# A change to a kernel

A Trainium2 kernel in raw Bass. Each change is traced through the code before it is run; then its result is given, and at the end why.

## The inputs

From the reference program:

~~~python
kernel_name = 'mk_xattn_ffn_d1_seqx_r8_465f9f'
~~~

The reference program's inputs, by name, type and shape:

~~~text
x: float32 [32, 64, 512]
ctx_4096: float32 [32, 64, 512]
L0_xattn_Wq: float32 [512, 4096]
L0_xattn_bq: float32 [4096]
L0_xattn_Wkv: float32 [512, 2048]
L0_xattn_bkv: float32 [2048]
L0_xattn_Wo: float32 [4096, 512]
L0_xattn_bo: float32 [512]
L0_ffn_router_w: float32 [8, 512]
L0_ffn_router_b: float32 [8]
L0_ffn_A: float32 [8, 16, 512]
L0_ffn_Bm: float32 [8, 512, 16]
~~~

## The kernel

This version passes the check below. Parts that the changes do not touch are left out, as marked.

~~~python
from contextlib import ExitStack
from itertools import count
import concourse.bass as bass
import concourse.mybir as mybir
F32 = mybir.dt.float32
F32R = mybir.dt.float32r
ACT = mybir.ActivationFunctionType
ALU = mybir.AluOpType
AX = mybir.AxisListType.X
P = 128
B, L, D = 32, 64, 512
NH, NKV, HD = 32, 8, 128
G = NH // NKV
KC = D // P
TOK = B * L
TILES = TOK // P
UTOK = 512
UNITS = TOK // UTOK
NU = NKV * UNITS
UB = UTOK // L
UT = UTOK // P
HP = G // 2
KVH = D // HD
CHUNKS = 2 * NKV // KVH // 2
PARTS = 2
PTILES = TILES // PARTS
STEPS = PARTS * CHUNKS
E, R = 8, 16
ER = E * R
FN = ER + E
ETILES = 8
EBATCHES = TILES // ETILES
ATT_SCALE = 1.0 / float(HD) ** 0.5
LN_EPS = 1e-5
LORA_SCALE = 8.0 / R
SKIP = -3.0e38
SLOTS = 3
LN_STEPS = 10
UNIT_TASKS = G + UT
def parse(line):
    return [(w.rstrip("0123456789"), int(w[1:])) if w[-1].isdigit() else (w,) for w in line.split()]
TENSOR_TAIL = parse(
    "A router f0 PV f1 Bm f2 W0 f3 D0 f4 D1 f5 D2 f6 D3 f7 D4 D5 D6 D7 W1 W2 W3 f8 f9 H0 D8 f10 D9 f11 e0 e1 D10 "
    "D11 e2 f12 e3 D12 f13 e4 D13 f14 e5 D14 f15 e6 D15 e7 H1 e8 e9 e10 e11 e12 e13 e14 e15")
VECTOR_TAIL = parse(
    "PV A router f0 n2 O f1 n3 Bm f2 n4 W0 f3 n5 f4 n6 f5 n7 f6 n8 f7 n9 R0 W1 G0 f8 n10 f9 n11 W2 H0 W3 f10 f11 "
    "e0 e1 S12 n12 n13 e2 f12 n14 e3 f13 n15 e4 f14 e5 f15 e6 e7 R1 G1 H1 e8 e9 e10 e11 e12 e13 e14 e15")
SCALAR_TAIL = parse("PV A router f0 O f1 Bm f2 f3 f4 f5 f6 f7 G0 f8 f9 H0 f10 f11 f12 f13 f14 f15 G1 H1")
def start_order():
    order = [("c", 0), ("c", 1), ("c", 2), ("c", 3)]
    for j in range(STEPS):
        part, chunk = j // CHUNKS, j % CHUNKS
        for t in range(PTILES):
            order.append(("V", j, t))
            if j == 0 and t == 0:
                order.append(("bias",))
            if chunk == 0 and t < 4:
                order.append(("c", part * PTILES + 4 + t))
            if t >= 4:
                order.append(("x", 4 * j + t - 4))
        for b in range(PTILES // 4):
            for k in range(KVH):
                order.append(("K", j, b, k))
                if b == 1 and chunk == CHUNKS - 1 and part + 1 < PARTS:
                    order.append(("c", (part + 1) * PTILES + k))
    return order
def start_vector_order(order):
    after = {}
    for j in range(STEPS):
        after["V", j, 1] = [("S", 4 * j)]
        first = ("c", j // CHUNKS * PTILES + 7) if j % CHUNKS == 0 else ("V", j, 3)
        after[first] = [("n", 4 * j), ("n", 4 * j + 1)]
        after["x", 4 * j] = [("n", 4 * j + 2)]
        after["x", 4 * j + 1] = [("n", 4 * j + 3)]
    steps = []
    for name in order:
        steps += [name] + after.get(name, [])
    return steps
def build(nc, x, ctx_in, wq, bq, wkv, bkv, wo, bo, router_w, router_b, A, Bm, out, keys_dram, values_dram):
    ctx = ExitStack()
    with ctx:
        def sb(name, shape, dt=F32):
            return ctx.enter_context(nc.sbuf_tensor(name, shape, dt))
        def sem(name):
            return ctx.enter_context(nc.semaphore(name))
# ... lines 86 to 95 left out
        rb_bc = sb("rb_bc", [P, E])
# ... lines 97 to 99 left out
        xT_h, xT_l = sb("xT_h", [P, KC, TOK], F32R), sb("xT_l", [P, KC, TOK], F32R)
# ... lines 101 to 105 left out
        oT_h, oT_l = sb("oT_h", [P, G, UTOK], F32R), sb("oT_l", [P, G, UTOK], F32R)
        cT = [tuple(q.rearrange("p b h l -> p (b h l)").rearrange("p (c n) -> p c n", c=KC) for q in (qT_h, qT_l)),
              (oT_h, oT_l)]
        (fw_h, bm_h), (fw_l, bm_l) = (
            (m[:, 0:KC * FN].rearrange("p (c n) -> p c n", c=KC), m[:, KC * FN:KC * FN + D])
            for m in (q.rearrange("p b h l -> p (b h l)") for q in (qT_h, qT_l)))
# ... lines 112 to 120 left out
        lg, lg2, sel1, sel2, mark = (
            s_mem[:, 2 * D + i * ETILES * E:2 * D + (i + 1) * ETILES * E].rearrange("p (t e) -> p t e", e=E)
            for i in range(5))
        m1, m2, top, diff, gate1, gate2 = (
            s_mem[:, 2 * D + 5 * ETILES * E + i * ETILES:2 * D + 5 * ETILES * E + (i + 1) * ETILES] for i in range(6))
        low_or_x = sb("low_or_x", [P, 2 * D])
        s_lo = low_or_x.rearrange("p (n l) -> p n l", l=L)
        xn = low_or_x.rearrange("p (t d) -> p t d", d=D)
        row_max = sb("row_max", [P, UB * HP])
        row_sum = sb("row_sum", [P, UB * HP])
        row_inv = sb("row_inv", [P, UB * HP])
        pT = sb("pT", [P, UB, HP, P], F32R)
        stats = sb("stats", [P, TILES, 6])
        mean, apart = sb("mean", [P, TILES]), sb("apart", [P, 4])
        rstd = sb("rstd", [P, TILES])
        exponent = sb("exponent", [P, 4])
        hwT_h, hwT_l = (o.rearrange("p h n -> p (h n)")[:, 0:ETILES * P] for o in (oT_h, oT_l))
        ring = ctx.enter_context(nc.psum_tensor("ring", [P, 2, 512], F32))
        att = ctx.enter_context(nc.psum_tensor("att", [P, 4, 512], F32))
        turn = ctx.enter_context(nc.psum_tensor("turn", [P, 2, 512], F32))
        att_s = att.rearrange("p n (b k l) -> p (n b) k l", k=2, l=L)
        att_o = att.rearrange("p n (b h l) -> p n b h l", b=2, h=G)
        att_f = att.rearrange("p n (t f) -> p (n t) f", t=2)
        bias_loaded, small_loaded, bc_loaded = sem("bias_loaded"), sem("small_loaded"), sem("bc_loaded")
        ident_cleared, ident_ready, const_ready = sem("ident_cleared"), sem("ident_ready"), sem("const_ready")
        w_loaded, wo_loaded, k_loaded, v_loaded = sem("w_loaded"), sem("wo_loaded"), sem("k_loaded"), sem("v_loaded")
        x_loaded = [sem(f"x_loaded{t}") for t in range(TILES)]
        c_loaded = [sem(f"c_loaded{t}") for t in range(PTILES)]
        kv_stored = [sem(f"kv_stored{t}") for t in range(SLOTS)]
        out_stored = sem("out_stored")
        ring_filled, tile_filled, scores_filled = sem("ring_filled"), sem("tile_filled"), sem("scores_filled")
        p_turned, o_filled = sem("p_turned"), sem("o_filled")
        experts_filled, hw_turned = sem("experts_filled"), sem("hw_turned")
        small_high, x_high, q_high, k_high = sem("small_high"), sem("x_high"), sem("q_high"), sem("k_high")
        s_lo_copied, exp_done = sem("s_lo_copied"), sem("exp_done")
        v_high, p_high, o_high = sem("v_high"), sem("p_high"), sem("o_high")
        w_high, wo_high = sem("w_high"), sem("wo_high")
        gate_exp, hw_high = sem("gate_exp"), sem("hw_high")
        ring_emptied, tile_emptied = sem("ring_emptied"), sem("tile_emptied")
        s_added, max_done = sem("s_added"), sem("max_done")
        sum_done, inv_done = sem("sum_done"), sem("inv_done")
        p_low, o_low, hw_low = sem("p_low"), sem("o_low"), sem("hw_low")
        ln_step, xn_ready, router_step, hw_ready = sem("ln_step"), sem("xn_ready"), sem("router_step"), sem("hw_ready")
# ... lines 164 to 166 left out
        START = start_order()
        ring_start = [name for name in START if name[0] not in ("c", "x")]
        ring_tail = [name for name in TENSOR_TAIL if name[0] in ("A", "router", "Bm", "W", "e")]
        pos = {name: n for n, name in enumerate(ring_start)}
        FIRST_UNIT = len(ring_start)
        TAIL_TASKS = FIRST_UNIT + G + UNIT_TASKS * (NU - 1)
        pos.update({name: TAIL_TASKS + n for n, name in enumerate(ring_tail)})
        def q_task(u, h):
            return FIRST_UNIT + h if isinstance(u, int) and u == 0 else FIRST_UNIT + G + UNIT_TASKS * (u - 1) + h
        def out_task(u, i):
            return FIRST_UNIT + G + UNIT_TASKS * (u - 1) + G + i
        def q_slot(u, h):
            return (FIRST_UNIT + h) % 2
        def out_slot(i):
            return out_task(1, i) % 2
        tile_no = {name: n for n, name in enumerate(name for name in START + TENSOR_TAIL if name[0] in "cxf")}
        norm_order = [name for name in START + TENSOR_TAIL if name[0] in "xf"]
        norm_no = {name: n for n, name in enumerate(norm_order)}
        batches = [("x", t) for t in range(0, TILES, 4)] + [("f", t) for t in range(0, TILES, 4)]
        kv_order = [name for name in START if name[0] in "KV"]
        kv_no = {name: m for m, name in enumerate(kv_order)}
        kv_value = []
        for m, name in enumerate(kv_order):
            kv_value.append((kv_value[m - SLOTS] if m >= SLOTS else 0) + (32 if name[0] == "V" else 16))
        def turned_tile(name):
            kind, t = name
            if kind != "c":
                return xT_h[:, :, t * P:(t + 1) * P], xT_l[:, :, t * P:(t + 1) * P]
            return tuple(part[:, :, (t % 4) * P:(t % 4 + 1) * P] for part in cT[t % PTILES // 4])
        block = ctx.enter_context(nc.Block())
        @block.sync
        def _(sp):
            def load_w(step, src, col):
                if not isinstance(step, int) or step > 0:
                    sp.wait_ge(wo_low, step * KC)
                sp.dma_start(raw[:], src[:, :, bass.ds(col, D)]).then_inc(w_loaded, 16)
            def load_wo(step, src):
                sp.wait_ge(w_low, step * KC + KC)
                sp.dma_start(raw[:], src).then_inc(wo_loaded, 16)
            def load_c(t):
                if t >= PTILES:
                    sp.wait_ge(tile_filled, tile_no["c", t - PTILES] + 1)
                sp.dma_start(c_stage[:, t % PTILES, :], c_rows[t * P:(t + 1) * P, :]).then_inc(c_loaded[t % PTILES], 16)
            def load_x(t):
                sp.dma_start(y[:, t, :], x_rows[t * P:(t + 1) * P, :]).then_inc(x_loaded[t], 16)
            def store_kv(name):
                m = kv_no[name]
                sp.wait_ge(ring_emptied, pos[name] + 1)
                part, chunk = name[1] // CHUNKS, name[1] % CHUNKS
                if name[0] == "V":
                    for i in range(2):
                        sp.dma_start(values_v[:, chunk * KVH:(chunk + 1) * KVH, 2 * (part * PTILES + name[2]) + i, :],
                                     kv_stage[i * L:(i + 1) * L, m % SLOTS, :].rearrange("p (g d) -> p g d", d=HD)
                                     ).then_inc(kv_stored[m % SLOTS], 16)
                else:
                    r0, c0 = (chunk * KVH + name[3]) * HD, (part * (PTILES // 4) + name[2]) * UTOK
                    sp.dma_start(keys_dram[r0:r0 + HD, c0:c0 + UTOK], kv_stage[:, m % SLOTS, :]).then_inc(kv_stored[m % SLOTS], 16)
            def values_weights(step):
                load_w(step, wkv_v, NKV * HD + step % CHUNKS * D)
# ... lines 226 to 234 left out
            for t in range(4):
                load_x(t)
            sp.dma_start(bo_bc, bo.rearrange("(a d) -> a d", a=1).broadcast_to([P, D])).then_inc(bc_loaded, 16)
            sp.dma_start(rb_bc[:], router_b.rearrange("(a d) -> a d", a=1).broadcast_to([P, E])).then_inc(bc_loaded, 16)
            for name in START:
                if name[0] in "KV":
                    if name[0] == "V" and name[2] == 0:
                        load_wo(name[1], wkv_v[:, :, name[1] % CHUNKS * D:(name[1] % CHUNKS + 1) * D])
                    if name == ("V", 0, 0):
                        sp.wait_ge(ring_filled, pos["bias",] + 1)
                        for t in range(4, TILES - PTILES):
                            load_x(t)
# ... lines 247 to 257 left out
                if name in (("K", 1, 1, 3), ("V", 2, 4)):
                    last = 11 if name[0] == "K" else 15
                    sp.wait_ge(tile_filled, tile_no["c", last] + 1)
                    for t in range(last - 3, last + 1):
                        load_x(t)
            def unit(g, T, first):
                step, u = STEPS + g, g * UNITS + T
                if first:
                    sp.wait_ge(resid_ready, TILES)
                    m = kv_no["K", 0, 0, 0]
                    sp.wait_ge(kv_stored[m % SLOTS], kv_value[m])
# ... lines 269 to 277 left out
                if T == 2 and isinstance(g, int) and g == NKV - 1:
# ... lines 279 to 281 left out
                    for c in range(KC):
                        sp.dma_start(bm_rows.rearrange("p (c e r) -> p c e r", c=KC, e=E)[:, c],
                                     Bm[:, c * P:(c + 1) * P, :].rearrange("e p r -> p e r")).then_inc(small_loaded, 16)
                elif T == 2:
                    load_w(step + 1, wq_v, (g + 1) * (G * HD))
                if first:
                    sp.wait_ge(ring_emptied, pos["V", STEPS - 1, PTILES - 1] + 1)
                    for m in range(SLOTS):
                        m += kv_no["V", 0, 3]
# ... lines 291 to 304 left out
            for t in range(TILES):
                sp.wait_ge(ring_emptied, pos["e", t] + 1)
                sp.dma_start(out_rows[t * P:(t + 1) * P, :], y[:, t, :]).then_inc(out_stored, 16)
            sp.wait_ge(out_stored, 16 * TILES)
        @block.gpsimd
        def _(pool):
# ... lines 311 to 318 left out
            pool.wait_ge(const_ready, 2)
            def low(dst, src, high_part):
                return nc.gpsimd.tensor_tensor(dst, src, high_part.bitcast(F32), ALU.subtract)
            def split_w(step, c):
                pool.wait_ge(w_high, step * KC + c + 1)
                low(w_l[:, c, :], raw[:, c, :], w_h[:, c, :]).then_inc(w_low, 1)
            def split_wo(step):
                for c in range(KC):
                    pool.wait_ge(wo_high, step * KC + c + 1)
                    low(wo_l[:, c, :], raw[:, c, :], wo_h[:, c, :]).then_inc(wo_low, 1)
            def shift(u, c):
                blocks = slice(c * UB, (c + 1) * UB)
                pool.wait_ge(max_done, u * 2 + c + 1)
                nc.gpsimd.tensor_tensor(s[:, blocks, :], s[:, blocks, :],
                                        row_max[:, blocks].unsqueeze(2).broadcast_to([P, UB, L]),
                                        ALU.subtract).then_inc(shifted, 1)
            def normalise(u, c):
                blocks = slice(c * UB, (c + 1) * UB)
                pool.wait_ge(inv_done, u * 2 + c + 1)
                nc.gpsimd.tensor_tensor(s[:, blocks, :], s[:, blocks, :],
                                        row_inv[:, blocks].unsqueeze(2).broadcast_to([P, UB, L]),
                                        ALU.mult).then_inc(probs_ready, 1)
            def root(kind, t0):
                pool.wait_ge(var_ready, batches.index((kind, t0)) + 1)
                nc.gpsimd.tensor_tensor(rstd[:, t0:t0 + 4], rstd[:, t0:t0 + 4], exponent[:],
                                        ALU.pow).then_inc(rstd_ready, 1)
            def unit(g, T, first):
# ... lines 346 to 349 left out
                pool.wait_ge(k_high, u + 1)
                low(kT[:, 1], k_raw[:], kT[:, 0]).then_inc(k_low, 1)
                pool.wait_ge(v_high, u + 1)
                low(v_l[:], v_raw[:], v_h[:]).then_inc(v_low, 1)
                if last_group and T >= 2:
                    root("f", 4 * (T - 2))
# ... lines 356 to 366 left out
            for j in range(STEPS):
# ... lines 368 to 371 left out
                for t in range(4 * j, 4 * j + 4):
                    pool.wait_ge(xn_ready, norm_no["x", t] + 1)
                    nc.gpsimd.tensor_tensor(y[:, t, :], y[:, t, :], bo_bc, ALU.add).then_inc(resid_ready, 1)
                for c in range(KC):
                    split_w(j + 1, c)
# ... lines 377 to 387 left out
        def _(act):
            def high(dst, src, bias_ap=None):
                if bias_ap is None:
                    return nc.scalar.activation(dst, src, ACT.Copy)
                return nc.scalar.activation(dst, src, ACT.Identity, bias=bias_ap)
            def split_w(step, c):
                if c == 0:
                    act.wait_ge(w_loaded, step * 16 + 16)
                high(w_h[:, c, :], raw[:, c, :]).then_inc(w_high, 1)
            def split_wo(step):
                act.wait_ge(wo_loaded, step * 16 + 16)
                for c in range(KC):
                    high(wo_h[:, c, :], raw[:, c, :]).then_inc(wo_high, 1)
            def tile_high(name):
                n = tile_no[name]
                act.wait_ge(tile_filled, n + 1)
                high(turned_tile(name)[0], turn[:, n % 2, :].rearrange("p (c n) -> p c n", c=KC)).then_inc(x_high, 1)
            def query_high(u, h):
                act.wait_ge(ring_filled, q_task(u, h) + 1)
                high(qT_h[:, :, h, :], ring[:, q_slot(u, h), :].rearrange("p (b l) -> p b l", l=L),
                     g_bias[:, h:h + 1]).then_inc(q_high, 1)
            def probs_high(u):
                for c in range(2):
                    act.wait_ge(p_turned, u * 2 - 1 + c)
                    t_c = turn[:, c, :].rearrange("p (b q) -> p b q", q=P)
                    high(pT[0:L, 4 * c:4 * c + 4, 0, :], t_c[0:L])
                    high(pT[L:P, 4 * c:4 * c + 4, 1, :], t_c[L:P]).then_inc(p_high, 1)
            def outputs_high(u):
                for j in range(4):
                    act.wait_ge(o_filled, u * 4 - 3 + j)
                    high(oT_h.rearrange("p h (n b l) -> p n b h l", b=2, l=L)[:, j], att_o[:, j]).then_inc(o_high, 1)
            def unit(g, T, first):
                step, u = STEPS + g, g * UNITS + T
# ... lines 421 to 424 left out
                if T == 0:
                    act.wait_ge(bias_ready, g + 1)
                query_high(u, 0)
                if T == 1:
                    if not second:
                        act.wait_ge(ring_filled, out_task(u - 1, UT - 1) + 1)
                    split_wo(step)
                if second:
# ... lines 433 to 436 left out
                if not second:
                    query_high(u, 1)
                act.wait_ge(k_loaded, u * 16 + 16)
                high(kT[:, 0], k_raw[:]).then_inc(k_high, 1)
                query_high(u, 2)
                act.wait_ge(v_loaded, u * 32 + 32)
                high(v_h[:], v_raw[:]).then_inc(v_high, 1)
                query_high(u, 3)
                for c in range(2):
                    act.wait_ge(scores_filled, u * 4 + 2 * c + 2)
                    blocks = slice(c * UB, (c + 1) * UB)
                    act.copy(s_lo[:, blocks, :], att_s[:, blocks, 1, :]).then_inc(s_lo_copied, 1)
                for c in range(2):
                    blocks = slice(c * UB, (c + 1) * UB)
                    act.wait_ge(shifted, u * 2 + c + 1)
                    nc.scalar.activation(s[:, blocks, :], s[:, blocks, :], ACT.Exp, scale=ATT_SCALE).then_inc(exp_done, 1)
                    if T == UNITS - 1 and not last_group:
                        split_w(step + 1, 2 * c)
                        split_w(step + 1, 2 * c + 1)
            for name in START:
# ... lines 457 to 462 left out
                elif name[0] == "V" and name[2] == 2:
                    if name[1] > 0:
                        act.wait_ge(ring_filled, pos["K", name[1] - 1, 1, KVH - 1] + 1)
                    split_wo(name[1])
                elif name[0] == "K" and name[2:] == (0, 0):
                    act.wait_ge(ring_filled, n)
                    for c in range(KC):
                        split_w(name[1] + 1, c)
# ... lines 471 to 478 left out
            for name in SCALAR_TAIL:
# ... lines 480 to 486 left out
                elif kind == "A":
                    act.wait_ge(ring_filled, n + 1)
                    high(fw_h[:, :, 0:ER], ring[:, n % 2, :].rearrange("p (c n) -> p c n", c=KC)).then_inc(small_high, 1)
                elif kind == "router":
                    act.wait_ge(ring_filled, n + 1)
                    high(fw_h[:, :, ER:FN], ring[:, n % 2, 0:KC * E].rearrange("p (c n) -> p c n", c=KC)).then_inc(small_high, 1)
                elif kind == "Bm":
                    act.wait_ge(ring_filled, n + 1)
                    high(bm_h, ring[:, n % 2, :]).then_inc(small_high, 1)
                elif kind == "G":
                    act.wait_ge(gate_diff, name[1] + 1)
                    nc.scalar.activation(diff, diff, ACT.Exp).then_inc(gate_exp, 1)
                else:
                    for c in range(2):
                        act.wait_ge(hw_turned, name[1] * 2 + c + 1)
                        if name[1] > 0:
                            act.wait_ge(ring_filled, pos["e", name[1] * ETILES - 1] + 1)
                        high(hwT_h[:, c * 512:(c + 1) * 512], turn[:, c, :]).then_inc(hw_high, 1)
        @block.vector
        def _(dve):
            def low(dst, src, high_part):
                return nc.vector.tensor_tensor(dst, src, high_part.bitcast(F32), ALU.subtract)
            def tile_low(name):
                hi, lo = turned_tile(name)
                n = tile_no[name]
                dve.wait_ge(x_high, n + 1)
                low(lo, turn[:, n % 2, :].rearrange("p (c n) -> p c n", c=KC), hi).then_inc(tile_emptied, 1)
            def keys_or_values(name):
                m, n = kv_no[name], pos[name]
                if m == 0:
                    dve.wait_ge(bias_loaded, 48)
                if m >= SLOTS:
                    dve.wait_ge(kv_stored[m % SLOTS], kv_value[m - SLOTS])
                dve.wait_ge(ring_filled, n + 1)
                chunk = name[1] % CHUNKS
                if name[0] == "V":
# ... lines 523 to 529 left out
            def ln_stats(kind, t0):
                for t in range(t0, t0 + 4):
                    tile_stats(kind, t)
                ln_combine(kind, t0)
            def tile_stats(kind, t):
                t0 = t // 4 * 4
                if kind == "f":
                    last = pos["W", 3] if t0 == TILES - 4 else out_task((NKV - 1) * UNITS + t0 // UT + 1, UT - 1)
                    dve.wait_ge(ring_emptied, last - 3 + t % 4 + 1)
                else:
                    dve.wait_ge(x_loaded[t], 16)
                nc.vector.bn_stats(stats[:, t, :], y[:, t, :]).then_inc(ln_step, 1)
            def ln_combine(kind, t0):
# ... lines 543 to 545 left out
                sq_e, sq_o = stats[:, four, 2], stats[:, four, 5]
                nc.vector.tensor_tensor(mean[:, four], mean_e, mean_o, ALU.add).then_inc(ln_step, 1)
                nc.vector.tensor_tensor(apart[:], mean_e, mean_o, ALU.subtract).then_inc(ln_step, 1)
                nc.vector.tensor_tensor(rstd[:, four], sq_e, sq_o, ALU.add).then_inc(ln_step, 1)
                dve.wait_ge(ln_step, done + 7)
                nc.vector.tensor_scalar(mean[:, four], mean[:, four], 0.5, None, ALU.mult).then_inc(ln_step, 1)
                nc.vector.tensor_tensor(apart[:], apart[:], apart[:], ALU.mult).then_inc(ln_step, 1)
                nc.vector.tensor_scalar(rstd[:, four], rstd[:, four], 1.0 / D, LN_EPS, ALU.mult,
                                        ALU.add).then_inc(ln_step, 1)
                dve.wait_ge(ln_step, done + 10)
                nc.vector.scalar_tensor_tensor(out=rstd[:, four], in0=apart[:], scalar=0.25, in1=rstd[:, four],
                                               op0=ALU.mult, op1=ALU.add).then_inc(var_ready, 1)
            def ln_tile(kind, t):
                n = norm_no[kind, t]
                if t % 4 == 0:
                    dve.wait_ge(rstd_ready, batches.index((kind, t)) + 1)
                if n >= 2:
                    dve.wait_ge(tile_filled, tile_no[norm_order[n - 2]] + 1)
                nc.vector.tensor_scalar(xn[:, n % 2, :], y[:, t, :], mean[:, t:t + 1], rstd[:, t:t + 1],
                                        ALU.subtract, ALU.mult).then_inc(xn_ready, 1)
            def s_max(u, c):
                blocks = slice(c * UB, (c + 1) * UB)
                dve.wait_ge(s_lo_copied, u * 2 + c + 1)
                nc.vector.tensor_tensor(s[:, blocks, :], att_s[:, blocks, 0, :], s_lo[:, blocks, :], ALU.add).then_inc(s_added, 1)
                dve.wait_ge(s_added, u * 2 + c + 1)
                nc.vector.tensor_reduce(row_max[:, blocks], s[:, blocks, :], AX, ALU.max).then_inc(max_done, 1)
            def s_sum(u, c):
                blocks = slice(c * UB, (c + 1) * UB)
                dve.wait_ge(exp_done, u * 2 + c + 1)
                nc.vector.tensor_reduce(row_sum[:, blocks], s[:, blocks, :], AX, ALU.add).then_inc(sum_done, 1)
                dve.wait_ge(sum_done, u * 2 + c + 1)
                nc.vector.reciprocal(row_inv[:, blocks], row_sum[:, blocks]).then_inc(inv_done, 1)
            def add_to_y(n, slot, t):
                dve.wait_ge(ring_filled, n + 1)
                nc.vector.tensor_tensor(y[:, t, :], ring[:, slot, :], y[:, t, :], ALU.add).then_inc(ring_emptied, 1)
            def query_low(u, h):
                dve.wait_ge(q_high, u * G + h + 1)
                nc.vector.scalar_tensor_tensor(
                    out=qT_l[:, :, h, :], in0=ring[:, q_slot(u, h), :].rearrange("p (b l) -> p b l", l=L),
                    scalar=g_bias[:, h:h + 1], in1=qT_h[:, :, h, :].bitcast(F32),
                    op0=ALU.add, op1=ALU.subtract).then_inc(ring_emptied, 1)
            def probs_low(u):
                for c in range(2):
                    dve.wait_ge(p_high, u * 2 - 1 + c)
                    t_c = turn[:, c, :].rearrange("p (b q) -> p b q", q=P)
                    b_c = slice(4 * c, 4 * c + 4)
                    low(pT[L:P, b_c, 0, :], t_c[0:L], pT[0:L, b_c, 0, :])
                    low(pT[0:L, b_c, 1, :], t_c[L:P], pT[L:P, b_c, 1, :]).then_inc(p_low, 1)
            def outputs_low(u):
                for j in range(4):
                    dve.wait_ge(o_high, u * 4 - 3 + j)
                    oh, ol = (o.rearrange("p h (n b l) -> p n b h l", b=2, l=L)[:, j] for o in (oT_h, oT_l))
                    low(ol, att_o[:, j], oh).then_inc(o_low, 1)
            def unit(g, T, first):
                u, T_prev = g * UNITS + T, (T + UNITS - 1) % UNITS
                def add_out(i):
                    if not first:
                        add_to_y(out_task(u, i), out_slot(i), T_prev * UT + i)
# ... lines 604 to 610 left out
                if second:
                    dve.wait_ge(resid_ready, TILES)
                    probs_low(u)
                    query_low(u, 1)
# ... lines 615 to 640 left out
                if last:
                    tile_stats("f", TILES - 5)
                    ln_combine("f", TILES - 8)
            steps = count(1)
            def chain(ins):
                ins.then_inc(router_step, 1)
                dve.wait_ge(router_step, next(steps))
            def over(v):
                return v.unsqueeze(2).broadcast_to([P, ETILES, E])
            def first_max(values, peak, sel):
                chain(nc.vector.tensor_reduce(peak, values, AX, ALU.max))
                chain(nc.vector.tensor_tensor(mark, values, over(peak), ALU.is_ge))
                chain(nc.vector.tensor_tensor(mark, mark, rev[:].unsqueeze(1).broadcast_to([P, ETILES, E]), ALU.mult))
                chain(nc.vector.tensor_reduce(top, mark, AX, ALU.max))
                chain(nc.vector.tensor_tensor(sel, mark, over(top), ALU.is_equal))
            def router_choice(batch):
                dve.wait_ge(experts_filled, (batch + 1) * ETILES)
                chain(nc.vector.tensor_tensor(lg, att_f[:, :, ER:FN], rb_bc[:].unsqueeze(1).broadcast_to([P, ETILES, E]), ALU.add))
                first_max(lg, m1, sel1)
                chain(nc.vector.scalar_tensor_tensor(out=lg2, in0=sel1, scalar=SKIP, in1=lg, op0=ALU.mult, op1=ALU.add))
                first_max(lg2, m2, sel2)
                nc.vector.tensor_tensor(diff, m2, m1, ALU.subtract).then_inc(gate_diff, 1)
            def router_gates(batch):
                dve.wait_ge(gate_exp, batch + 1)
                chain(nc.vector.tensor_scalar(top, diff, 1.0, 1.0 / LORA_SCALE, ALU.add, ALU.mult))
                chain(nc.vector.reciprocal(gate1, top))
                chain(nc.vector.tensor_tensor(gate2, gate1, diff, ALU.mult))
                chain(nc.vector.tensor_tensor(sel1, sel1, over(gate1), ALU.mult))
                chain(nc.vector.tensor_tensor(sel2, sel2, over(gate2), ALU.mult))
                chain(nc.vector.tensor_tensor(sel1, sel1, sel2, ALU.add))
                for c in range(2):
                    if batch > 0:
                        dve.wait_ge(hw_turned, 2 * batch)
                    ts = slice(4 * c, 4 * c + 4)
                    nc.vector.tensor_tensor(hw[:, ts, :].rearrange("p t (e r) -> p t e r", e=E),
                                            att_f[:, ts, 0:ER].rearrange("p t (e r) -> p t e r", e=E),
                                            sel1[:, ts, :].unsqueeze(3).broadcast_to([P, 4, E, R]),
                                            ALU.mult).then_inc(hw_ready, 1)
            def hw_lows(batch):
                for c in range(2):
                    dve.wait_ge(hw_high, batch * 2 + c + 1)
                    low(hwT_l[:, c * 512:(c + 1) * 512], turn[:, c, :], hwT_h[:, c * 512:(c + 1) * 512]).then_inc(hw_low, 1)
            dve.wait_ge(const_ready, 2)
            for name in start_vector_order(START):
                kind, n = name[0], pos.get(name)
                if kind == "bias":
                    dve.wait_ge(ring_filled, n + 1)
                    nc.vector.tensor_copy(bias[:], ring[:, n % 2, 0:NH + NKV]).then_inc(ring_emptied, 1)
                    dve.wait_ge(ring_emptied, n + 1)
                elif kind in "KV":
                    keys_or_values(name)
                elif kind == "S":
                    ln_stats("x", name[1])
                elif kind == "n":
                    ln_tile("x", name[1])
                else:
                    tile_low(name)
            dve.wait_ge(bc_loaded, 32)
# ... lines 699 to 706 left out
            for name in VECTOR_TAIL:
# ... lines 708 to 718 left out
                elif kind == "A":
                    dve.wait_ge(small_high, 1)
                    low(fw_l[:, :, 0:ER], ring[:, n % 2, :].rearrange("p (c n) -> p c n", c=KC), fw_h[:, :, 0:ER]).then_inc(ring_emptied, 1)
                elif kind == "router":
                    dve.wait_ge(small_high, 2)
                    low(fw_l[:, :, ER:FN], ring[:, n % 2, 0:KC * E].rearrange("p (c n) -> p c n", c=KC), fw_h[:, :, ER:FN]).then_inc(ring_emptied, 1)
                elif kind == "Bm":
                    dve.wait_ge(small_high, 3)
                    low(bm_l, ring[:, n % 2, :], bm_h).then_inc(ring_emptied, 1)
                elif kind == "PV":
                    probs_low(NU)
# ... lines 730 to 738 left out
        def _(pe):
            mm = nc.tensor.matmul
            def passes(dst, stat, mov, start, stop):
                mm(dst, stat[0], mov[0], start=start, stop=False)
                mm(dst, stat[0], mov[1], start=False, stop=False)
                return mm(dst, stat[1], mov[0], start=False, stop=stop)
            def wait_slot(n):
                if not isinstance(n, int) or n >= 2:
                    pe.wait_ge(ring_emptied, n - 1)
            def turn_columns(dst, src, width=P):
                rows = src.shape[0]
                for c in range(KC):
                    last = nc.tensor.transpose(dst[:, c * width:(c + 1) * width], src[:, c * P:(c + 1) * P],
                                               ident[0:rows, 0:rows])
                return last
            def turn_tile(name):
                (kind, t), n = name, tile_no[name]
                if kind == "c":
                    pe.wait_ge(c_loaded[t % PTILES], 16 * (t // PTILES + 1))
                    src = c_stage[:, t % PTILES, :]
                else:
                    pe.wait_ge(xn_ready, norm_no[name] + 1)
                    src = xn[:, norm_no[name] % 2, :]
                if n >= 2:
                    pe.wait_ge(tile_emptied, n - 1)
                if kind == "f" and t < 2:
                    pe.wait_ge(p_low, NU * 2)
                if kind == "f" and t in (10, 11):
                    pe.wait_ge(hw_low, t - 10 + 1)
                turn_columns(turn[:, n % 2, :], src).then_inc(tile_filled, 1)
            def values(name):
                _, step, t = name
                n = pos[name]
                tile = ("c", step // CHUNKS * PTILES + t)
                pe.wait_ge(tile_emptied, tile_no[tile] + 1)
                wait_slot(n)
                tokens_h, tokens_l = turned_tile(tile)
                for c in range(KC):
                    if t == 0:
                        pe.wait_ge(w_low, step * KC + c + 1)
                    last = passes(ring[:, n % 2, :], (tokens_h[:, c], tokens_l[:, c]), (w_h[:, c, :], w_l[:, c, :]),
                                  c == 0, c == KC - 1)
                last.then_inc(ring_filled, 1)
            def keys(name):
                _, step, b, k = name
                n, cols = pos[name], slice(k * HD, (k + 1) * HD)
                wait_slot(n)
                for c in range(KC):
                    if b == 0 and k == 0:
                        pe.wait_ge(wo_low, step * KC + c + 1)
                    last = passes(ring[:, n % 2, :], (wo_h[:, c, cols], wo_l[:, c, cols]),
                                  (cT[b][0][:, c, :], cT[b][1][:, c, :]), c == 0, c == KC - 1)
                last.then_inc(ring_filled, 1)
            def queries(g, T, u, h):
                tok, cols = slice(T * UTOK, (T + 1) * UTOK), slice(h * HD, (h + 1) * HD)
                wait_slot(q_task(u, h))
                for c in range(KC):
                    if T == 0 and h == 0:
                        pe.wait_ge(w_low, (STEPS + g) * KC + c + 1)
                    last = passes(ring[:, q_slot(u, h), :], (w_h[:, c, cols], w_l[:, c, cols]),
                                  (xT_h[:, c, tok], xT_l[:, c, tok]), c == 0, c == KC - 1)
                last.then_inc(ring_filled, 1)
            def out_project(u, n, slot, i):
                pe.wait_ge(o_low, u * 4 - 3 + i)
                wait_slot(n)
                tok = slice(i * P, (i + 1) * P)
                for h in range(G):
                    last = passes(ring[:, slot, :], (oT_h[:, h, tok], oT_l[:, h, tok]),
                                  (wo_h[:, h, :], wo_l[:, h, :]), h == 0, h == G - 1)
                last.then_inc(ring_filled, 1)
            def scores(u, first):
                pe.wait_ge(ring_emptied, q_task(u, G - 1) + 1)
# ... lines 811 to 821 left out
            def turn_probs(u, first):
                for c in range(2):
                    pe.wait_ge(probs_ready, u * 2 + c + 1)
                    if not first:
                        pe.wait_ge(p_low, u * 2)
                    for b in range(4 * c, 4 * c + 4):
                        last = nc.tensor.transpose(turn[:, c, (b % 4) * P:(b % 4 + 1) * P],
                                                   s[:, HP * b:HP * b + HP, :].rearrange("p k l -> p (k l)"), ident[:])
                    last.then_inc(p_turned, 1)
            def outputs(u):
                pe.wait_ge(v_low, u)
                for b in range(UB):
                    if b % 4 == 0:
                        pe.wait_ge(p_low, u * 2 - 1 + b // 4)
                    dst = att[:, b // 2, (b % 2) * 256:(b % 2 + 1) * 256]
                    probs = pT[:, b, :, :].rearrange("p k l -> p (k l)")
                    mm(dst, v_h[:, b, :], probs, start=True, stop=False)
                    last = mm(dst, v_l[:, b, :], probs, start=False, stop=True)
                    if b % 2:
                        last.then_inc(o_filled, 1)
# ... lines 842 to 850 left out
                if not second:
                    queries(g, T, u, 1)
                for h in range(2, G):
                    queries(g, T, u, h)
                if T == 1:
                    pe.wait_ge(wo_low, (STEPS + g) * KC + KC)
                if not first:
                    out_project(u, out_task(u, 0), out_slot(0), 0)
                scores(u, first)
                if not first:
                    for i in range(1, UT):
                        out_project(u, out_task(u, i), out_slot(i), i)
                if not first:
                    turn_probs(u, first)
            def down(t):
                batch, i = t // ETILES, t % ETILES
                if batch == 0:
                    pe.wait_ge(o_low, NU * 4)
                else:
                    pe.wait_ge(hw_ready, 2 * batch)
                pe.wait_ge(ring_emptied, pos["Bm",] + 1)
                pe.wait_ge(tile_emptied, tile_no["f", t] + 1)
                sl = slice(t * P, (t + 1) * P)
                for c in range(KC):
                    last = passes(att_f[:, i, 0:FN], (xT_h[:, c, sl], xT_l[:, c, sl]),
                                  (fw_h[:, c, :], fw_l[:, c, :]), c == 0, c == KC - 1)
                last.then_inc(experts_filled, 1)
            def turn_products(batch):
                for c in range(2):
                    pe.wait_ge(hw_ready, batch * 2 + c + 1)
                    pe.wait_ge(tile_emptied, tile_no["f", 9 if batch == 0 else TILES - 1] + 1)
                    for t in range(4 * c, 4 * c + 4):
                        last = nc.tensor.transpose(turn[:, c, (t % 4) * P:(t % 4 + 1) * P], hw[:, t, :], ident[:])
                    last.then_inc(hw_turned, 1)
            def up(t):
                n, batch, i = pos["e", t], t // ETILES, t % ETILES
                pe.wait_ge(hw_low, batch * 2 + i // 4 + 1)
                wait_slot(n)
                sl = slice(i * P, (i + 1) * P)
                passes(ring[:, n % 2, :], (hwT_h[:, sl], hwT_l[:, sl]), (bm_h, bm_l),
                       True, True).then_inc(ring_filled, 1)
            pe.wait_ge(ident_ready, 1)
            for name in START:
                kind, n = name[0], pos.get(name)
                if kind == "bias":
                    rows = NH + NKV
                    wait_slot(n)
                    pe.wait_ge(bias_loaded, 48)
                    nc.tensor.transpose(ring[:, n % 2, 0:rows], bias_rows, ident[0:rows, 0:rows]).then_inc(ring_filled, 1)
                elif kind == "V":
                    values(name)
                elif kind == "K":
                    keys(name)
                else:
                    turn_tile(name)
            pe.wait_ge(tile_emptied, tile_no["x", TILES - 1] + 1)
            unit(0, 0, True)
            for T in range(1, UNITS):
# ... lines 909 to 914 left out
            for name in TENSOR_TAIL:
# ... lines 916 to 920 left out
                elif kind == "A":
                    pe.wait_ge(small_loaded, 16 * (2 + KC))
                    wait_slot(n)
                    turn_columns(ring[:, n % 2, :], a_rows).then_inc(ring_filled, 1)
                elif kind == "router":
                    wait_slot(n)
                    turn_columns(ring[:, n % 2, :], router_rows, E).then_inc(ring_filled, 1)
                elif kind == "Bm":
                    wait_slot(n)
                    turn_columns(ring[:, n % 2, :], bm_rows).then_inc(ring_filled, 1)
                elif kind == "f":
                    turn_tile(name)
# ... lines 933 to 938 left out
_INS = ["x", "ctx_4096", "L0_xattn_Wq", "L0_xattn_bq", "L0_xattn_Wkv", "L0_xattn_bkv", "L0_xattn_Wo", "L0_xattn_bo",
        "L0_ffn_router_w", "L0_ffn_router_b", "L0_ffn_A", "L0_ffn_Bm"]
def kernel(**inputs):
# ... lines 942 to 947 left out
    for name in _INS:
        a = _np.ascontiguousarray(inputs[name])
        arrays[f"in_{name}_dram"] = a
        args.append(nc.dram_tensor(f"in_{name}_dram", a.shape, _mybir.dt.from_np(a.dtype), kind="ExternalInput").ap())
    args.append(nc.dram_tensor("out_dram", (B, L, D), F32, kind="ExternalOutput").ap())
    args.append(nc.dram_tensor("keys_dram", (NKV * HD, TOK), F32, kind="Internal").ap())
    args.append(nc.dram_tensor("values_dram", (NKV * L, B * HD), F32, kind="Internal").ap())
# ... lines 955 to 958 left out
~~~

## The check

Each version is built for the chip and then run in the instruction-level simulator with its race detector on. The run must end, and the outputs must be finite and agree with the reference within bounds. A version can fail by a data race, a semaphore race, a deadlock, NaN or inf, wrong values, a read of memory that it has not written, or a refusal by the build. The simulator fills memory that was never written with NaN and refuses most reads of bytes that still belong to an earlier tile.

## Change 1, to the kernel above

~~~diff
--- before.py
+++ after.py
@@ -40,12 +40,12 @@
 def parse(line):
     return [(w.rstrip("0123456789"), int(w[1:])) if w[-1].isdigit() else (w,) for w in line.split()]
 TENSOR_TAIL = parse(
-    "A router f0 PV f1 Bm f2 W0 f3 D0 f4 D1 f5 D2 f6 D3 f7 D4 D5 D6 D7 W1 W2 W3 f8 f9 H0 D8 f10 D9 f11 e0 e1 D10 "
-    "D11 e2 f12 e3 D12 f13 e4 D13 f14 e5 D14 f15 e6 D15 e7 H1 e8 e9 e10 e11 e12 e13 e14 e15")
+    "A router f0 PV f1 Bm f2 W0 f3 W1 f4 D0 f5 W2 D1 f6 D2 W3 f7 D3 f8 D4 f9 D5 f10 D6 f11 f12 f13 D7 D8 D9 D10 "
+    "H0 D11 D12 f14 f15 D13 e0 D14 e1 D15 e2 e3 e4 e5 H1 e6 e7 e8 e9 e10 e11 e12 e13 e14 e15")
 VECTOR_TAIL = parse(
-    "PV A router f0 n2 O f1 n3 Bm f2 n4 W0 f3 n5 f4 n6 f5 n7 f6 n8 f7 n9 R0 W1 G0 f8 n10 f9 n11 W2 H0 W3 f10 f11 "
-    "e0 e1 S12 n12 n13 e2 f12 n14 e3 f13 n15 e4 f14 e5 f15 e6 e7 R1 G1 H1 e8 e9 e10 e11 e12 e13 e14 e15")
-SCALAR_TAIL = parse("PV A router f0 O f1 Bm f2 f3 f4 f5 f6 f7 G0 f8 f9 H0 f10 f11 f12 f13 f14 f15 G1 H1")
+    "PV A router f0 n2 O f1 n3 Bm f2 n4 W0 f3 n5 W1 f4 n6 f5 n7 W2 f6 n8 W3 f7 n9 f8 n10 S12 f9 n11 f10 n12 f11 "
+    "n13 f12 n14 f13 n15 R0 G0 H0 f14 f15 e0 e1 R1 e2 e3 G1 e4 e5 H1 e6 e7 e8 e9 e10 e11 e12 e13 e14 e15")
+SCALAR_TAIL = parse("PV A router f0 O f1 Bm f2 f3 f4 f5 f6 f7 f8 f9 f10 f11 f12 f13 G0 H0 f14 f15 G1 H1")
 def start_order():
     order = [("c", 0), ("c", 1), ("c", 2), ("c", 3)]
     for j in range(STEPS):
@@ -134,13 +134,13 @@
         mean, apart = sb("mean", [P, TILES]), sb("apart", [P, 4])
         rstd = sb("rstd", [P, TILES])
         exponent = sb("exponent", [P, 4])
-        hwT_h, hwT_l = (o.rearrange("p h n -> p (h n)")[:, 0:ETILES * P] for o in (oT_h, oT_l))
+        hwT_h, hwT_l = (o.rearrange("p h n -> p (h n)").rearrange("p (k n) -> p k n", k=EBATCHES) for o in (oT_h, oT_l))
         ring = ctx.enter_context(nc.psum_tensor("ring", [P, 2, 512], F32))
         att = ctx.enter_context(nc.psum_tensor("att", [P, 4, 512], F32))
         turn = ctx.enter_context(nc.psum_tensor("turn", [P, 2, 512], F32))
         att_s = att.rearrange("p n (b k l) -> p (n b) k l", k=2, l=L)
         att_o = att.rearrange("p n (b h l) -> p n b h l", b=2, h=G)
-        att_f = att.rearrange("p n (t f) -> p (n t) f", t=2)
+        att_f = att[:, :, 0:3 * FN].rearrange("p n (k f) -> p n k f", f=FN)
         bias_loaded, small_loaded, bc_loaded = sem("bias_loaded"), sem("small_loaded"), sem("bc_loaded")
         ident_cleared, ident_ready, const_ready = sem("ident_cleared"), sem("ident_ready"), sem("const_ready")
         w_loaded, wo_loaded, k_loaded, v_loaded = sem("w_loaded"), sem("wo_loaded"), sem("k_loaded"), sem("v_loaded")
@@ -193,6 +193,12 @@
             if kind != "c":
                 return xT_h[:, :, t * P:(t + 1) * P], xT_l[:, :, t * P:(t + 1) * P]
             return tuple(part[:, :, (t % 4) * P:(t % 4 + 1) * P] for part in cT[t % PTILES // 4])
+        EXPERT_BANKS = ((0, 1, 2), (3, 0, 1))
+        def expert_place(t):
+            batch, i = t // ETILES, t % ETILES
+            return EXPERT_BANKS[batch][i // 3], i % 3
+        def expert_banks(batch):
+            return [(bank, slice(3 * n, min(3 * n + 3, ETILES))) for n, bank in enumerate(EXPERT_BANKS[batch])]
         block = ctx.enter_context(nc.Block())
         @block.sync
         def _(sp):
@@ -499,9 +505,7 @@
                 else:
                     for c in range(2):
                         act.wait_ge(hw_turned, name[1] * 2 + c + 1)
-                        if name[1] > 0:
-                            act.wait_ge(ring_filled, pos["e", name[1] * ETILES - 1] + 1)
-                        high(hwT_h[:, c * 512:(c + 1) * 512], turn[:, c, :]).then_inc(hw_high, 1)
+                        high(hwT_h[:, name[1], c * 512:(c + 1) * 512], turn[:, c, :]).then_inc(hw_high, 1)
         @block.vector
         def _(dve):
             def low(dst, src, high_part):
@@ -655,7 +659,11 @@
                 chain(nc.vector.tensor_tensor(sel, mark, over(top), ALU.is_equal))
             def router_choice(batch):
                 dve.wait_ge(experts_filled, (batch + 1) * ETILES)
-                chain(nc.vector.tensor_tensor(lg, att_f[:, :, ER:FN], rb_bc[:].unsqueeze(1).broadcast_to([P, ETILES, E]), ALU.add))
+                for bank, ts in expert_banks(batch):
+                    n = ts.stop - ts.start
+                    last = nc.vector.tensor_tensor(lg[:, ts, :], att_f[:, bank, 0:n, ER:FN],
+                                                   rb_bc[:].unsqueeze(1).broadcast_to([P, n, E]), ALU.add)
+                chain(last)
                 first_max(lg, m1, sel1)
                 chain(nc.vector.scalar_tensor_tensor(out=lg2, in0=sel1, scalar=SKIP, in1=lg, op0=ALU.mult, op1=ALU.add))
                 first_max(lg2, m2, sel2)
@@ -668,18 +676,18 @@
                 chain(nc.vector.tensor_tensor(sel1, sel1, over(gate1), ALU.mult))
                 chain(nc.vector.tensor_tensor(sel2, sel2, over(gate2), ALU.mult))
                 chain(nc.vector.tensor_tensor(sel1, sel1, sel2, ALU.add))
-                for c in range(2):
-                    if batch > 0:
-                        dve.wait_ge(hw_turned, 2 * batch)
-                    ts = slice(4 * c, 4 * c + 4)
+                if batch > 0:
+                    dve.wait_ge(hw_turned, 2 * batch)
+                for bank, ts in expert_banks(batch):
+                    n = ts.stop - ts.start
                     nc.vector.tensor_tensor(hw[:, ts, :].rearrange("p t (e r) -> p t e r", e=E),
-                                            att_f[:, ts, 0:ER].rearrange("p t (e r) -> p t e r", e=E),
-                                            sel1[:, ts, :].unsqueeze(3).broadcast_to([P, 4, E, R]),
+                                            att_f[:, bank, 0:n, 0:ER].rearrange("p t (e r) -> p t e r", e=E),
+                                            sel1[:, ts, :].unsqueeze(3).broadcast_to([P, n, E, R]),
                                             ALU.mult).then_inc(hw_ready, 1)
             def hw_lows(batch):
                 for c in range(2):
                     dve.wait_ge(hw_high, batch * 2 + c + 1)
-                    low(hwT_l[:, c * 512:(c + 1) * 512], turn[:, c, :], hwT_h[:, c * 512:(c + 1) * 512]).then_inc(hw_low, 1)
+                    low(hwT_l[:, batch, c * 512:(c + 1) * 512], turn[:, c, :], hwT_h[:, batch, c * 512:(c + 1) * 512]).then_inc(hw_low, 1)
             dve.wait_ge(const_ready, 2)
             for name in start_vector_order(START):
                 kind, n = name[0], pos.get(name)
@@ -763,8 +771,8 @@
                     pe.wait_ge(tile_emptied, n - 1)
                 if kind == "f" and t < 2:
                     pe.wait_ge(p_low, NU * 2)
-                if kind == "f" and t in (10, 11):
-                    pe.wait_ge(hw_low, t - 10 + 1)
+                if kind == "f" and t >= TILES - 2:
+                    pe.wait_ge(hw_low, t - (TILES - 2) + 1)
                 turn_columns(turn[:, n % 2, :], src).then_inc(tile_filled, 1)
             def values(name):
                 _, step, t = name
@@ -863,22 +871,22 @@
                 if not first:
                     turn_probs(u, first)
             def down(t):
-                batch, i = t // ETILES, t % ETILES
-                if batch == 0:
+                bank, place = expert_place(t)
+                if t < ETILES + 3:
                     pe.wait_ge(o_low, NU * 4)
                 else:
-                    pe.wait_ge(hw_ready, 2 * batch)
+                    pe.wait_ge(hw_ready, bank + 1)
                 pe.wait_ge(ring_emptied, pos["Bm",] + 1)
                 pe.wait_ge(tile_emptied, tile_no["f", t] + 1)
                 sl = slice(t * P, (t + 1) * P)
                 for c in range(KC):
-                    last = passes(att_f[:, i, 0:FN], (xT_h[:, c, sl], xT_l[:, c, sl]),
+                    last = passes(att_f[:, bank, place, :], (xT_h[:, c, sl], xT_l[:, c, sl]),
                                   (fw_h[:, c, :], fw_l[:, c, :]), c == 0, c == KC - 1)
                 last.then_inc(experts_filled, 1)
             def turn_products(batch):
                 for c in range(2):
-                    pe.wait_ge(hw_ready, batch * 2 + c + 1)
-                    pe.wait_ge(tile_emptied, tile_no["f", 9 if batch == 0 else TILES - 1] + 1)
+                    pe.wait_ge(hw_ready, batch * 3 + 2 + c)
+                    pe.wait_ge(tile_emptied, tile_no["f", TILES - 3 if batch == 0 else TILES - 1] + 1)
                     for t in range(4 * c, 4 * c + 4):
                         last = nc.tensor.transpose(turn[:, c, (t % 4) * P:(t % 4 + 1) * P], hw[:, t, :], ident[:])
                     last.then_inc(hw_turned, 1)
@@ -887,7 +895,7 @@
                 pe.wait_ge(hw_low, batch * 2 + i // 4 + 1)
                 wait_slot(n)
                 sl = slice(i * P, (i + 1) * P)
-                passes(ring[:, n % 2, :], (hwT_h[:, sl], hwT_l[:, sl]), (bm_h, bm_l),
+                passes(ring[:, n % 2, :], (hwT_h[:, batch, sl], hwT_l[:, batch, sl]), (bm_h, bm_l),
                        True, True).then_inc(ring_filled, 1)
             pe.wait_ge(ident_ready, 1)
             for name in START:
~~~

### Trace

1. The hunks in order.
   - Tail strings: new order of W, D, f, R, G, H, e on TensorE, VectorE and ScalarE.
   - `hwT_h, hwT_l`: all of oT, as [P, 2, 1024], instead of its first half.
   - `att_f`: three 136-column places per bank of `att`.
   - New `EXPERT_BANKS`, `expert_place`, `expert_banks`.
   - ScalarE H: batch index on `hwT_h`; the `ring_filled` wait is gone.
   - `router_choice`: three adds into `lg`, the last one chained.
   - `router_gates`: three increments of `hw_ready` per batch, not two.
   - `hw_lows`: batch index.
   - `turn_tile`: the `hw_low` wait moves from f10/f11 to f14/f15.
   - `down`, `turn_products`, `up`: new places and counts.

2. Shapes. E=8 and R=16 give ER=128 and FN=136. `att[:, :, 0:3 * FN]` takes columns 0:408 of each 512-column bank, so places lie at 0, 136 and 272. Each output stays in one 2 KiB bank. For oT, G*UTOK = 2048 = 2*1024, and each half holds ETILES*P = 1024 columns. Slices and unsqueezes give [P,3,8,16] or [P,2,8,16] operands on all sides. No memory is added.

3. Bank map. Batch 0: tiles 0-2 in bank 0, 3-5 in bank 1, 6-7 in bank 2. Batch 1: tiles 8-10 in bank 3, 11-13 in bank 0, 14-15 in bank 1. `expert_banks` gives slices 0:3, 3:6 and 6:8, agreeing with `i // 3, i % 3`. Does a later place's start flag spoil an earlier place? The Trainium skill's PSUM page says that `first_mm` clears bits over the whole bank, not data. Each D issues its twelve matmuls without another D between them, so the earlier group is already complete. The sums survive.

4. Who uses a bank before D writes it? D0 to D10 wait `o_low >= NU * 4`, which follows the last reads of `att_o` by both ScalarE and VectorE. That covers bank 3 for D8-D10. D11-D13 (bank 0) wait `hw_ready >= 1`; D14-D15 (bank 1) wait 2. The first increment of G0 comes from its read of bank 0, the second from bank 1, and R0's reads precede both on VectorE. While R0 and G0 read banks 0, 1 and 2, TensorE can be writing only bank 3 (D8-D10), `turn` or `ring`. R1 waits `experts_filled >= 16`, after which no D remains. No same-bank overlap is left.

5. `turn_products` counts. Batch 0: c=0 waits 2 and reads hw tiles 0-3, which come from increments 1 (0-2) and 2 (3-5). c=1 waits 3 and reads 4-7. Batch 1: c=0 waits 5, c=1 waits 6, with increments 4, 5, 6 covering 0-2, 3-5, 6-7. Overwriting `hw` in G1 is held by `hw_turned >= 2`, placed before all three writes. The counts fit.

6. `router_choice` now has two adds without an increment. Can `first_max` read `lg` before they land? `chain(last)` waits for the third add. On the VectorE page, the queue is strict FIFO and the next op starts only after the earlier op's pipe empties, so the third's completion follows the first two. The three write disjoint slices. `chain` still advances `router_step` by one per call, matching `next(steps)`.

7. `turn` slots. There are 16 c and 16 x tiles, so f0 is number 32; f14 is 46 (slot 0) and f15 is 47 (slot 1). H0 writes both slots after `tile_emptied` covers f13 (number 45). f14 waits `hw_low >= 1` and f15 waits 2, so each waits for its half to be read by ScalarE and then VectorE. H1 waits for f15 emptied. The moved wait matches the moved H0, which now stands after f13 on all three engines.

8. The removed ScalarE wait guarded batch 1's overwrite of `hwT_h` while e0-e7 still read it. Batch 1 now goes to columns 1024:2048. Could that half still be read as oT? W0-W3 are its last readers, on TensorE before H0; the matmuls complete in program order, and ScalarE writes only after `hw_turned`. VectorE's `hwT_l` follows `hw_high`. `up` reads `hwT_*[:, batch, sl]` after `hw_low >= batch * 2 + i // 4 + 1`. The removal closes on the separate halves.

9. Ring order. TensorE: A, router, Bm, W0-W3, e0-e15. VectorE drains the same sequence, ScalarE reads A, router, Bm. Positions and parities stay as before. e0 needs W2 emptied, e2 needs e0 emptied.

10. Deadlock, early part. VectorE's n_t waits for f_(t-2) filled; TensorE's f_t waits for n_t and f_(t-2) emptied. VectorE n5 needs f3, then W1 needs TensorE's W1, which needs only Bm emptied. D0 needs O, already passed on VectorE after n2. W2 on TensorE precedes D1; W3 needs W1 emptied. S12 stands after VectorE's own W3, so its `ring_emptied` waits are met. n12 waits Pool's `rstd_ready`; the call for batch 12 is in unprinted Pool lines, unchanged, and S12 still raises `var_ready` in the same batch order.

11. Deadlock, late part. TensorE f13 needs n13 and f11 emptied; VectorE then does f13, n15, R0. R0 needs D7, which needs f7 emptied. G0 on ScalarE follows f13 and needs `gate_diff`. VectorE G0 raises `hw_ready` to 3, TensorE passes D8-D10 and H0, ScalarE H0 and VectorE H0 follow, then f14 and f15. TensorE issues D13, e0, D14, e1, D15. D15 needs f15 emptied, which VectorE does before e0. R1 then has 16. TensorE e2 and e3 need e0 and e1 emptied; e5 needs e3, drained before G1. H1 on TensorE follows e5 and needs `hw_ready` 5 and 6 from G1, whose `gate_exp` comes from ScalarE after f15. VectorE H1 follows e5. Every wait has an earlier producer.

12. Are y's normalisations read before expert sums change y? n15 precedes e0 on VectorE, so all xn reads come before any expert add, and S12 likewise. VectorE's FIFO and pipe drain order the write after the reads.

13. Forecast. The riskiest new access is batch 1 reusing bank 0 in D11 while VectorE works through batch 0. It is closed by `pe.wait_ge(hw_ready, bank + 1)` with one increment per bank in order. No fault was found; the residual doubt is in the unprinted tail dispatch and Pool lines. The change should pass.

Verdict before the run: it passes the check (chance of passing: 88 in 100).

### Result

The version passed the check.

## Why change 1 passed

A near version failed with a data race:

~~~text
PsumBankConflict: PSUM bank conflict (core 0): DVE READ(att) and the earlier PE WRITE(att) both use PSUM bank 2, partitions 0-31, and nothing orders them: the earlier instruction is PE instruction #5937 and engine DVE is only synchronized with PE instructions through #5925.
Prior Instruction I-6614 :  PE Matmult out=[dt.float32@att_set+272:[[2048, 128], [1, 136]]] in=[dt.float32r@qT_h_set+408:[[2048, 128], [1, 136]], dt.float32r@xT_l_set+7168:[[8192, 128], [1, 128]]] start_tensor_calc=False stop_tensor_calc=True tile_size=(128, 128) tile_position=(0, 0)  update:S[experts_filled]++1
[cut]
~~~

From that version to this one (the hunks that bear on the fault; one other is left out):

~~~diff
--- before.py
+++ after.py
@@ -42,5 +42,5 @@
 TENSOR_TAIL = parse(
     "A router f0 PV f1 Bm f2 W0 f3 W1 f4 D0 f5 W2 D1 f6 D2 W3 f7 D3 f8 D4 f9 D5 f10 D6 f11 f12 f13 D7 D8 D9 D10 "
-    "D11 H0 D12 D13 f14 f15 e0 D14 e1 D15 e2 e3 e4 e5 H1 e6 e7 e8 e9 e10 e11 e12 e13 e14 e15")
+    "H0 D11 D12 f14 f15 D13 e0 D14 e1 D15 e2 e3 e4 e5 H1 e6 e7 e8 e9 e10 e11 e12 e13 e14 e15")
 VECTOR_TAIL = parse(
     "PV A router f0 n2 O f1 n3 Bm f2 n4 W0 f3 n5 W1 f4 n6 f5 n7 W2 f6 n8 W3 f7 n9 f8 n10 S12 f9 n11 f10 n12 f11 "
@@ -194,9 +194,10 @@
                 return xT_h[:, :, t * P:(t + 1) * P], xT_l[:, :, t * P:(t + 1) * P]
             return tuple(part[:, :, (t % 4) * P:(t % 4 + 1) * P] for part in cT[t % PTILES // 4])
+        EXPERT_BANKS = ((0, 1, 2), (3, 0, 1))
         def expert_place(t):
-            if t < ETILES:
-                return t // 2, t % 2, t
-            bank, third = (t - ETILES) % 4, 2 - (t - ETILES) // 4
-            return bank, third, 2 * bank + third - 1
+            batch, i = t // ETILES, t % ETILES
+            return EXPERT_BANKS[batch][i // 3], i % 3
+        def expert_banks(batch):
+            return [(bank, slice(3 * n, min(3 * n + 3, ETILES))) for n, bank in enumerate(EXPERT_BANKS[batch])]
         block = ctx.enter_context(nc.Block())
         @block.sync
@@ -659,7 +660,8 @@
             def router_choice(batch):
                 dve.wait_ge(experts_filled, (batch + 1) * ETILES)
-                for i in range(2):
-                    last = nc.vector.tensor_tensor(lg.rearrange("p (n k) e -> p n k e", k=2)[:, :, i], att_f[:, :, batch + i, ER:FN],
-                                                   rb_bc[:].unsqueeze(1).broadcast_to([P, 4, E]), ALU.add)
+                for bank, ts in expert_banks(batch):
+                    n = ts.stop - ts.start
+                    last = nc.vector.tensor_tensor(lg[:, ts, :], att_f[:, bank, 0:n, ER:FN],
+                                                   rb_bc[:].unsqueeze(1).broadcast_to([P, n, E]), ALU.add)
                 chain(last)
                 first_max(lg, m1, sel1)
@@ -677,9 +679,9 @@
                 if batch > 0:
                     dve.wait_ge(hw_turned, 2 * batch)
-                for bank in range(4):
-                    ts = slice(2 * bank, 2 * bank + 2)
+                for bank, ts in expert_banks(batch):
+                    n = ts.stop - ts.start
                     nc.vector.tensor_tensor(hw[:, ts, :].rearrange("p t (e r) -> p t e r", e=E),
-                                            att_f[:, bank, batch:batch + 2, 0:ER].rearrange("p t (e r) -> p t e r", e=E),
-                                            sel1[:, ts, :].unsqueeze(3).broadcast_to([P, 2, E, R]),
+                                            att_f[:, bank, 0:n, 0:ER].rearrange("p t (e r) -> p t e r", e=E),
+                                            sel1[:, ts, :].unsqueeze(3).broadcast_to([P, n, E, R]),
                                             ALU.mult).then_inc(hw_ready, 1)
             def hw_lows(batch):
@@ -870,6 +872,6 @@
                     turn_probs(u, first)
             def down(t):
-                bank, third, _ = expert_place(t)
-                if t < ETILES + 4:
+                bank, place = expert_place(t)
+                if t < ETILES + 3:
                     pe.wait_ge(o_low, NU * 4)
                 else:
@@ -879,10 +881,10 @@
                 sl = slice(t * P, (t + 1) * P)
                 for c in range(KC):
-                    last = passes(att_f[:, bank, third, :], (xT_h[:, c, sl], xT_l[:, c, sl]),
+                    last = passes(att_f[:, bank, place, :], (xT_h[:, c, sl], xT_l[:, c, sl]),
                                   (fw_h[:, c, :], fw_l[:, c, :]), c == 0, c == KC - 1)
                 last.then_inc(experts_filled, 1)
             def turn_products(batch):
                 for c in range(2):
-                    pe.wait_ge(hw_ready, batch * 4 + 2 * c + 2)
+                    pe.wait_ge(hw_ready, batch * 3 + 2 + c)
                     pe.wait_ge(tile_emptied, tile_no["f", TILES - 3 if batch == 0 else TILES - 1] + 1)
                     for t in range(4 * c, 4 * c + 4):
~~~

The change moves batch 1's first expert matmuls (D8-D10) ahead of H0, so on TensorE they can run while VectorE is still reading batch 0 in R0 and G0. The weak point is which `att` banks they write. The PSUM page gives the rule: a TensorE write and a VectorE read of one bank and quadrant must be ordered, whatever columns they use.

Here `EXPERT_BANKS = ((0, 1, 2), (3, 0, 1))` puts D8-D10 in `att` bank 3, while batch 0 occupies banks 0-2 and `expert_banks` makes R0 and G0 read only those. D11-D15 return to banks 0 and 1, but take `pe.wait_ge(hw_ready, bank + 1)`; they also follow H0, whose second half already waits for `hw_ready` 3.

The near version put tile 8 at bank 0, third 2, under `if t < ETILES + 4`, so of the waits that guard `att` it had only `o_low`, and R0 read all four banks. The message fits exactly. Output offset 272 is place 2 of `att` bank 0, and `xT_l` offset 7168 is 3*2048 + 8*128, so the write is D8's last matmul. VectorE was synchronized only through #5925, twelve matmuls earlier, which is the end of D7. "PSUM bank 2" is `att`'s first bank, likely because `ring` takes two.

The trace in hindsight. The forecast was right. Step 4 decided it: D8-D10 have bank 3 to themselves while R0 and G0 read banks 0-2.

Step 10 is false in "needs only Bm emptied": `out_project` also waits `o_low, u * 4 - 3 + i`; VectorE's O comes earlier, so no deadlock follows.

Step 6 is false in "the next op starts only after the earlier op's pipe empties": the VectorE page says a next op that is not held starts earlier. Its finding can rest on the strict FIFO, which the PSUM and TensorE pages state, not the VectorE page.

Step 12 repeats that error in "pipe drain". The order holds by semaphore: `add_to_y` waits `ring_filled`, and TensorE reaches e0 only after f15, which waited for n15's `xn_ready`.

Step 13 credits `hw_ready, bank + 1` for D11; H0, ahead of it on TensorE, already waited for 3.

Steps 10 and 11 relied on left-out tail dispatch and Pool lines; the pass settles in the simulator that these orders do not deadlock. A chip run: not run.

To carry over. When matmuls of a later batch are moved ahead of the reads of an earlier batch, list the PSUM banks each side touches, not the columns, and find for every shared bank the wait that orders the pair.
